# A change to a kernel

A Trainium2 kernel in raw Bass. Each change is traced through the code before it is run; then its result is given, and at the end why.

## The inputs

From the reference program:

~~~python
kernel_name = 'mk_xattn_ffn_d2_seqx_r4_84d180'
~~~

The reference program's inputs, by name, type and shape:

~~~text
x: float32 [2, 1024, 256]
ctx_1024: float32 [2, 154, 256]
mask_Bx1xSxS2_ik1: int32 [2, 1, 1024, 154]
L0_xattn_Wq: float32 [256, 256]
L0_xattn_Wk: float32 [256, 256]
L0_xattn_Wv: float32 [256, 256]
L0_ffn_w1: float32 [1024, 256]
L0_ffn_b1: float32 [1024]
L0_ffn_w2: float32 [256, 1024]
L0_ffn_b2: float32 [256]
L1_xattn_wq: float32 [256, 256]
L1_xattn_wk: float32 [256, 256]
L1_xattn_wv: float32 [256, 256]
L1_xattn_wo: float32 [256, 256]
L1_xattn_bq: float32 [256]
L1_xattn_bk: float32 [256]
L1_xattn_bv: float32 [256]
L1_xattn_bo: float32 [256]
L1_ffn_w1: float32 [1024, 256]
L1_ffn_b1: float32 [1024]
L1_ffn_w2: float32 [256, 1024]
L1_ffn_b2: float32 [256]
~~~

## The kernel

This version passes the check below. Parts that the changes do not touch are left out, as marked.

~~~python
from contextlib import ExitStack
import concourse.bass as bass
from concourse import mybir
ALU = mybir.AluOpType
ACT = mybir.ActivationFunctionType
AX_X = mybir.AxisListType.X
F32 = mybir.dt.float32
F32R = mybir.dt.float32r
BF16 = mybir.dt.bfloat16
F16 = mybir.dt.float16
F8 = mybir.dt.float8e4
I16 = mybir.dt.int16
# ... lines 13 to 15 left out
B, S, D = 2, 1024, 256
NK = 154
KA = P
KR = NK - KA
# ... lines 20 to 24 left out
NBLK = B * S // TB
BPB = S // TB
TPB = TB // P
TPS = S // P
NT = B * S // P
HG = 4
QD = P // HG
NG = H // HG
GF = HG * HD
# ... lines 34 to 41 left out
def layers_kernel(nc, x, ctxT, maskT, ident, groupsel, wq0, wk0T, wv0T, w1_0, b1_0, w2_0, b2_0,
                  wq1T, wk1T, wv1T, wo1T, bq1, bk1, bv1, bo1, w1_1T, b1_1, w2_1T, b2_1, out):
    with ExitStack() as ctx:
# ... lines 45 to 49 left out
        credits = {"pe": [], "act": [], "dve": [], "pool": [], "sp": []}
        credit_of = {}
        def sem(name):
            return ctx.enter_context(nc.semaphore(name))
        def ring(engine, name, n=1):
            s = sem(name)
# ... lines 56 to 68 left out
        gsel = sb("gsel", [P, HG])
# ... lines 70 to 74 left out
        ctx_sb = sb("ctx_sb", [P, DC, B * NK])
        big_r = rounded_view("big_r", [P, 8192])
        big = sb("big", [P, FC * B * S])
# ... lines 78 to 80 left out
        mraw = big[:, 12288:16384].bitcast(I32).rearrange("p (k t) -> p k t", k=2)
# ... lines 82 to 92 left out
        b2e16 = big[:, 8704:8832].bitcast(F16)
        xn3T = big_r[:].rearrange("p (r c t) -> p r c t", r=2, c=DC)
        w1eh = rounded_view("w1eh", [P, DC, F])
        r2 = sb("r2", [P, 5024])
        wq0_sb = r2[:, 0:512].rearrange("p (c d) -> p c d", c=DC)
        wk0_sb = r2[:, 512:1024].rearrange("p (c d) -> p c d", c=DC)
        wv0_sb = r2[:, 1024:1536].rearrange("p (c d) -> p c d", c=DC)
        k0T = r2[:, 1536:2152].rearrange("p (c n) -> p c n", c=DC)
        g0 = r2[:, 2152:2768].rearrange("p (c n) -> p c n", c=DC)
        v0a = r2[:, 2768:3280].rearrange("p (b d) -> p b d", b=B)
        v0r = r2[:, 3280:3792].rearrange("p (b d) -> p b d", b=B)
        probT = r2[:, 3792:4816].rearrange("p (b t) -> p b t", b=2)
        xqT = r2[:, 0:2048].bitcast(BF16).rearrange("p (c n) -> p c n", c=DC)
        yT = r2[:, 0:2048].rearrange("p (b c t) -> p b c t", b=2, c=DC)
        nmax, nbias = sb("nmax", [P, NT]), sb("nbias", [P, NT])
        wmean = sb("wmean", [P, DC])
        qscale, qshift = sb("qscale", [P, NT]), sb("qshift", [P, NT])
        rsum = sb("rsum", [P, NT])
        rinv = sb("rinv", [P, NT])
        r3 = sb("r3", [P, 4096])
        w1q = r3[:, 0:1024].bitcast(BF16).rearrange("p (m d) -> p m d", m=FC)
        w2q = r3[:, 1024:2048].bitcast(BF16).rearrange("p (c f) -> p c f", c=DC)
        probs = r3[:, 2048:3328].rearrange("p (t n) -> p t n", n=KA + QD)
        restT = r3[:, 3328:3584].rearrange("p (b t) -> p b t", b=2)
        hq = r3[:].bitcast(BF16).rearrange("p (b m t) -> p b m t", b=2, m=FC)
        x3 = r3[:].rearrange("p (t d) -> p t d", t=NT)
        r4 = sb("r4", [P, 2048])
        hqi = [a.bitcast(I16).rearrange("p (m t) -> p m t", m=FC) for a in (r4[:], r2[:, 2048:4096])]
        qT = r4[:].rearrange("p (b g t) -> p b g t", b=2, g=NQ)
        w1qT = r4[:, 0:1024].bitcast(BF16).rearrange("p (c f) -> p c f", c=DC)
        w2qT = sb("w2qT", [P, FC, D], BF16)
        xnTh = rounded_view("xnTh", [P, DC, TB])
        xnT = sb("xnT", [P, DC, TB])
        xnTl = sb("xnTl", [P, DC, TB], F32R)
        st = sb("st", [P, 8, TPB // 2, 6])
        ve = sb("ve", [P, NT])
        nmean = sb("nmean", [P, NT])
        rstd = sb("rstd", [P, NT])
        nmr = sb("nmr", [P, NT])
        sw1, rw1 = sb("sw1", [P, FC]), sb("rw1", [P, FC])
        sw2, rw2 = sb("sw2", [P, DC]), sb("rw2", [P, DC])
        s2c, bqc = sb("s2c", [P, DC]), sb("bqc", [P, DC])
        b1c = sb("b1c", [P, FC])
        b2c = sb("b2c", [P, DC])
        rowmax, xmax = sb("rowmax", [P, NT]), sb("xmax", [P, NT])
        sc = sb("sc", [P, 8])
        s1w, b1i = sb("s1w", [P, FC]), sb("b1i", [P, FC])
        hmx, hm8 = sb("hmx", [P, FC, 3]), sb("hm8", [P, FC])
        sc2 = sb("sc2", [P, FC])
        wqh = sb("wqh", [P, DC, D], F32R)
        wk1_sb = sb("wk1_sb", [P, DC, D])
        wql = sb("wql", [P, DC, D], F32R)
        wq1_sb = sb("wq1_sb", [P, DC, NG * P])
        wv1_sb, wo1_sb = sb("wv1_sb", [P, DC, D]), sb("wo1_sb", [P, DC, D])
        bqraw, bkraw = sb("bqraw", [P, NG]), sb("bkraw", [P, NG])
        bq1c, bk1c = sb("bq1c", [P, NQ]), sb("bk1c", [P, NQ])
        bv1c, bo1row, borow = sb("bv1c", [P, DC]), sb("bo1row", [P, D]), sb("borow", [P, D])
        bks = sb("bks", [P, NG])
        ctxr = sb("ctxr", [P, B, DC, QD])
        kz = sb("kz", [P, B, NG, KA + QD])
        vhead = sb("vhead", [P, B, H, QD])
        vpack = sb("vpack", [P, B, NG, QD])
        mask = sb("mask", [P, 2, B * S], U8)
        rden = sb("rden", [P, TPB, H])
        w1el = rounded_view("w1el", [P, DC, F])
        w1e_sb = sb("w1e_sb", [P, DC, F])
        b1e = sb("b1e", [P, FC])
        w2e8 = sb("w2e8", [P, FC, D], F8)
        b2erow = sb("b2erow", [P, D])
        d_k0, d_q0, d_v0, d_f0, d_mask, d_l1, d_w2e, d_f1, stored = (
            sem(n) for n in ("d_k0", "d_q0", "d_v0", "d_f0", "d_mask", "d_l1", "d_w2e", "d_f1", "stored"))
        d_x = [sem(f"d_x{blk}") for blk in range(NBLK)]
        passed = sem("passed")
        raw_zero, pool_const, dve_const = sem("raw_zero"), sem("pool_const"), sem("dve_const")
        warm_ok, g_cent = sem("warm_ok"), sem("g_cent")
        p_k, p_v, p_g, p_ke, p_ve, p_ge = (sem("p_" + n) for n in ("k", "v", "g", "ke", "ve", "ge"))
        w_abs, w_bias, w_s, w_sc, w_rn, w_q, w_T, w_ev = (
            sem("w_" + n) for n in ("abs", "bias", "s", "sc", "rn", "q", "T", "ev"))
        k_zero, k_sel, k_col, k_ctxr, k_mm, kz_act, kz_dve, v_mm, v_bias, v_ev, m_ok, e_w2, e_b2, e_hi, e_lo, wq_hi, wq_lo = (
            sem(n) for n in ("k_zero", "k_sel", "k_col", "k_ctxr", "k_mm", "kz_act", "kz_dve", "v_mm", "v_bias", "v_ev", "m_ok", "e_w2", "e_b2",
                             "e_hi", "e_lo", "wq_hi", "wq_lo"))
        class Norm:
            def __init__(self, n, copier):
                self.n, self.stats, self.nmean = n, sem(f"ln{n}_stats"), sem(f"ln{n}_nmean")
                self.var, self.rstd, self.nmr, self.xn = (sem(f"ln{n}_{s}") for s in ("var", "rstd", "nmr", "xn"))
                self.T = ring("pe", f"ln{n}_T", TPB)
                self.xnT = ring(copier, f"ln{n}_xnT", 2)
                self.xnTl = ring("dve", f"ln{n}_xnTl", 2)
        LN = [Norm(n, "act") for n in range(4)]
        a_rmax, a_nmax, a_rinv, a_scaled, a_scaledv, a_pad = (
            sem("a_" + n) for n in ("rmax", "nmax", "rinv", "scaled", "scaledv", "pad"))
        a_T, a_xT, a_alpha, a_prob, a_PT, a_RT, a_rT, a_mT, a_VR, a_AV, a_x1 = (
            sem("a_" + n) for n in ("T", "xT", "alpha", "prob", "PT", "RT", "rT", "mT", "VR", "AV", "x1"))
        s_chain, s_col, g_T, s_max, g_bc, s_cols, s_in_ok, s_hid_ok = (
            sem(n) for n in ("s_chain", "s_col", "g_T", "s_max", "g_bc", "s_cols", "s_in_ok", "s_hid_ok"))
        b_ia, b_iv, b_T, b_xq, b_xqa, b_xqT, b_xqTv = (sem("b_" + n) for n in ("ia", "iv", "T", "xq", "xqa", "xqT", "xqTv"))
        b_mm, b_h = sem("b_mm"), sem("b_h")
        c_rn, c_rnd, c_hq, c_x2 = sem("c_rn"), sem("c_rnd"), ring("dve", "c_hq", 4), sem("c_x2")
        c_mm, c_y, c_back = ring("pe", "c_mm", 2 * DC), sem("c_y"), sem("c_back")
        q_mm, q_ok, q_bo, x_bo = ring("pe", "q_mm"), sem("q_ok"), sem("q_bo"), sem("x_bo")
        t_qk, t_pv, t_OT, t_aT, t_op = (ring("pe", "t_" + n, c) for n, c in
                                        (("qk", UNITS), ("pv", 4), ("OT", 2), ("aT", 2), ("op", 2)))
        t_exp, t_oT, t_aTe = ring("act", "t_exp", 2), ring("act", "t_oT", 2), sem("t_aTe")
        t_msk, t_rden = sem("t_msk"), sem("t_rden")
        t_attn, t_x3 = ring("dve", "t_attn", 1), ring("dve", "t_x3", 1)
        f_mm, f_h8 = ring("pe", "f_mm", 1), ring("act", "f_h8", 4)
        f_out = ring("pe", "f_out", 2 * TPB)
        f_y16, f_y = ring("dve", "f_y16", 2), ring("dve", "f_y", TPB)
        def held(eng):
            eng.sem_inc(passed, 1)
        def once(w, k):
            return w[:, k, :].rearrange("p (g r f) -> p g r f", r=2, f=GF)[:, :, 0, :]
        def head_of(g, t):
            return 2 * HG * (g // 2) + 2 * t + g % 2
        def rest_exps(blk):
            return exps if blk % 2 else rest_even
        def cols2(i):
            return slice(2 * P * i, 2 * P * (i + 1))
        def turn_bank(i, blk):
            return 4 + 2 * i if blk else 2 + i
        def query_bank(g, blk):
            return 6 + g if blk else 2 + g
        def slot_of(g, t):
            return t ^ g
        def pack_of(g, s):
            return 2 * (g // 2) + ((g % 2) ^ (s % 2))
        def turned_pair(i, blk):
            return ps[:, turn_bank(i, blk), :].rearrange("p (c t) -> p c t", c=DC)
        def out_banks(blk):
            return 4 + DC * (blk % 2)
        def converted(blk, half, by_dve):
            return sum((m in DVE_INT[b]) == by_dve for b in range(blk + 1) for m in range(FC)
                       if b < blk or m < FC // 2 * (half + 1))
        def hidden_bank(u):
            return (1, 3, 6)[u % 2 if u < 4 else (u + 1) % 3]
        def tiles(blk, j=0, n=1):
            return bass.ds(TPB * blk + j, n)
        def tile_stats(ln, blk):
            return st[:, 2 * ln.n + blk % 2].rearrange("p i (e s) -> p (i e) s", s=3)
        def norm_pair_stats(dve, ln, src, t):
            blk, i = t // TPB, t % TPB // 2
            if ln is not LN[0] and blk > 1:
                dve.wait_ge(ln.nmean, blk - 1)
            nc.vector.bn_stats(st[:, 2 * ln.n + blk % 2, i, :], src[:, t:t + 2, :].rearrange("p t d -> p d t")
                               ).then_inc(ln.stats, 1)
        def norm_block_var(dve, ln, blk):
            dve.wait_ge(ln.stats, TPB // 2 * (blk + 1))
            nc.vector.tensor_scalar(ve[:, tiles(blk, 0, TPB)], tile_stats(ln, blk)[:, :, 2], 1.0 / D, LN_EPS, ALU.mult,
                                    ALU.add).then_inc(ln.var, 1)
        def norm_rstd(pool, ln, blk):
            sl = tiles(blk, 0, TPB)
            pool.wait_ge(ln.stats, TPB // 2 * (blk + 1))
            nc.gpsimd.tensor_tensor(nmean[:, sl], tile_stats(ln, blk)[:, :, 1], minus[:], ALU.mult).then_inc(ln.nmean, 1)
            pool.wait_ge(ln.var, blk + 1)
            nc.gpsimd.tensor_tensor(rstd[:, sl], ve[:, sl], mhalf[:], ALU.pow).then_inc(ln.rstd, 1)
            pool.wait_ge(ln.rstd, blk + 1)
            pool.wait_ge(ln.nmean, blk + 1)
            nc.gpsimd.tensor_tensor(nmr[:, sl], nmean[:, sl], rstd[:, sl], ALU.mult).then_inc(ln.nmr, 1)
        def norm_apply(act, ln, src, t, j):
            act.wait_ge(ln.T, done(ln.T, t + 1 - TPB))
            nc.scalar.activation(stage[:, j, :], src[:, bass.ds(t, 1), :], ACT.Identity, bias=nmr[:, bass.ds(t, 1)],
                                 scale=rstd[:, bass.ds(t, 1)]).then_inc(ln.xn, 1)
        def norm_turn(pe, ln, t, j, first=0):
            pe.wait_ge(ln.xn, t + 1)
            pe.wait_ge(ln.xnT, done(ln.xnT, t - 1))
            if ln is LN[3]:
                pe.wait_ge(ln.xnTl, done(ln.xnTl, t - 1))
            for c in range(DC):
                last = nc.tensor.transpose(ps[:, first + j % 2, c * P:(c + 1) * P], stage[:, j, c * P:(c + 1) * P], idf[:])
            last.then_inc(ln.T, 1)
        def turned(j, first=0):
            return ps[:, first + j % 2, 0:DC * P].rearrange("p (c t) -> p c t", c=DC)
        block = ctx.enter_context(nc.Block())
        @block.sync
        def _(sp):
            chunks = "(c p) n -> p c n"
            def row(v):
                return v.rearrange("(a d) -> a d", a=1).partition_broadcast(P)
            def load_x(blk):
                sp.dma_start(x_sb[:, TPB * blk:TPB * (blk + 1), :],
                             x[TB * blk:TB * (blk + 1), :].rearrange("(t p) d -> p t d", p=P)).then_inc(d_x[blk], 16)
            sp.dma_start(ctx_sb[:], ctxT.rearrange(chunks, p=P)).then_inc(d_k0, 16)
            sp.dma_start(wk0_sb, wk0T.rearrange(chunks, p=P)).then_inc(d_k0, 16)
            sp.dma_start(wq0_sb, wq0.rearrange(chunks, p=P)).then_inc(d_q0, 16)
            sp.dma_start(idf[:], ident).then_inc(d_q0, 16)
            load_x(0)
            sp.dma_start(wv0_sb, wv0T.rearrange(chunks, p=P)).then_inc(d_v0, 16)
            sp.dma_start(gsel[:], groupsel).then_inc(d_v0, 16)
            for blk in range(1, NBLK):
                load_x(blk)
            sp.dma_start(w1raw, w1_0.rearrange("(m p) d -> p m d", p=P)).then_inc(d_f0, 16)
# ... lines 284 to 289 stand in the diff
            for w, s in ((wv1_sb, wv1T), (wq1_sb, wq1T)):
                sp.dma_start(w[:], s.rearrange(chunks, p=P)).then_inc(d_l1, 16)
            for c in range(DC):
                for u in range(2):
                    sp.dma_start(wo1_sb[GF * u:GF * (u + 1), c, :],
                                 wo1T.rearrange("(c t u d) n -> c u t d n", c=DC, u=2, d=HD)[c, u]).then_inc(d_l1, 16)
            for w, s in ((bqraw, bq1), (bkraw, bk1)):
                sp.dma_start(w[:], s).then_inc(d_l1, 16)
            for u in range(2):
                for c in range(DC):
                    sp.dma_start(bv1c[GF * u:GF * (u + 1), c:c + 1],
# ... lines 301 to 310 stand in the diff
            sp.dma_start(b2erow[:], row(b2_1)).then_inc(d_f1, 16)
            out_v = out.rearrange("(t p) d -> p t d", p=P)
            with sp.Fori(0, NBLK) as blk:
                sp.wait_ge(f_y, done(f_y, TPB * blk + TPB))
                sp.dma_start(out_v[:, tiles(blk, 0, TPB), :], x3[:, tiles(blk, 0, TPB), :]).then_inc(stored, 16)
            sp.wait_ge(stored, 16 * NBLK)
        @block.tensor
        def _(pe):
            mm = nc.tensor.matmul
            give_credits(pe, "pe")
            def bank(k, n, m=P):
                return ps[0:m, k, 0:n]
            pe.wait_ge(warm_ok, 1)
            for _ in range(4):
                mm(bank(7, TB), warm_t[:, 0:P], warm_t, start=True, stop=True)
            pe.wait_ge(d_k0, 32)
            for m in range(DC):
                for k in range(DC):
                    last = mm(bank(1 + m, B * NK), wk0_sb[:, k, m * P:(m + 1) * P], ctx_sb[:, k, :],
                              start=(k == 0), stop=(k == DC - 1))
            last.then_inc(p_k, 1)
            def turn0(p):
                if p % 2 == 0:
                    pe.wait_ge(d_x[p // 2], 16)
                    if p >= TPB:
                        pe.wait_ge(a_rT, p // 2 - 1)
                pe.wait_ge(a_xT, p)
                for jj in range(2):
                    for c in range(DC):
                        at = P * (2 * c + jj)
                        last = nc.tensor.transpose(ps[:, 0, at:at + P], x_sb[:, 2 * p + jj, c * P:(c + 1) * P], idf[:])
                last.then_inc(a_T, 1)
            def main_values_projection(b):
                if b == 0:
                    pe.wait_ge(d_v0, 32)
                for k in range(DC):
                    last = mm(ps[:, 6, D * b:D * (b + 1)], ctx_sb[:, k, b * NK:b * NK + KA], wv0_sb[:, k, :],
                              start=(k == 0), stop=(k == DC - 1))
                last.then_inc(p_v, 1)
            def packed_values_projection(b):
                if b == 0:
                    pe.wait_ge(k_ctxr, B)
                for k in range(DC):
                    for j in range(TPB):
                        last = mm(ps[QD * j:QD * (j + 1), 7, D * b:D * (b + 1)], ctxr[:, b, k, :], wv0_sb[:, k, :],
                                  start=(k == 0), stop=(k == DC - 1), skip_group_check=True, tile_position=(0, QD * j))
                last.then_inc(p_v, 1)
            def alpha(p):
                if p == 0:
                    pe.wait_ge(p_ge, 1)
                pe.wait_ge(a_xT, p + 1)
                if p > 1:
                    pe.wait_ge(a_prob, 2 * (p - 1))
                for jj in range(2):
                    for k in range(DC):
                        at = 2 * P * (p % 2) + P * jj
                        last = mm(ps[:, 1 + p % 2, NK * jj:NK * (jj + 1)], xnT[:, k, at:at + P],
                                  g0[:, k, NK * (p // TPB):NK * (p // TPB + 1)], start=(k == 0), stop=(k == DC - 1))
                last.then_inc(a_alpha, 1)
            def prob_turn(p):
                pe.wait_ge(a_scaled, p + 1)
                pe.wait_ge(a_scaledv, p + 1)
                if p % 2 == 0 and p:
                    pe.wait_ge(a_mT, p // 2)
                for t in (2 * p, 2 * p + 1):
                    last = nc.tensor.transpose(ps[:, 3, P * (t % TPB):P * (t % TPB + 1)], probs[:, t % (2 * TPB), 0:KA], idf[:])
                last.then_inc(a_PT, 1)
            def rest_turn(b):
                pe.wait_ge(a_xT, min(2 * b + 4, NT // 2))
                for j in range(TPB):
                    last = mm(ps[QD * j:QD * (j + 1), 0, 0:P], probs[:, TPB * (b % 2) + j, KA:KA + QD], idf[:], start=True,
                              stop=True, skip_group_check=True, tile_position=(0, QD * j))
                last.then_inc(a_RT, 1)
            def rest_values0(b):
# ... lines 385 to 389 left out
                for j in range(TPB):
                    row = slice(QD * j, QD * (j + 1))
# ... lines 392 to 399 left out
            def keys_projection(g):
                if g == 0:
                    pe.wait_ge(d_l1, 240)
                pe.wait_ge(a_prob, NT - 2 + 2 * g)
                for k in range(DC):
                    last = mm(bank(1 + g, B * NK), wk1_sb[:, k, g * P:(g + 1) * P], ctx_sb[:, k, :],
# ... lines 406 to 409 left out
            for m in range(DC):
                for k in range(DC):
                    last = mm(bank(4 + m, B * NK), wq0_sb[:, k, m * P:(m + 1) * P], k0T[:, k, :],
                              start=(k == 0), stop=(k == DC - 1))
            last.then_inc(p_g, 1)
            pe.wait_ge(d_q0, 32)
# ... lines 416 to 460 left out
            def values_projection(b):
                for k in range(DC):
                    last = mm(bank(6 + b, D), ctx_sb[:, k, b * NK:b * NK + KA], wv1_sb[:, k, :], start=(k == 0),
                              stop=(k == DC - 1))
                last.then_inc(v_mm, 1)
            def rest_values_projection(b):
                for a in range(2):
                    for k in range(DC):
                        for s in range(HG):
                            pair = [8 * a + 2 * (s ^ (2 * a + (n ^ (s % 2)))) + (n ^ (s % 2)) for n in range(2)]
                            at = 256 + 64 * b + 32 * a
                            last = mm(ps[QD * s:QD * (s + 1), 6, at:at + 32].rearrange("p (n d) -> p n d", d=HD),
# ... lines 473 to 476 left out
                                      tile_position=(0, QD * s))
# ... lines 478 to 495 left out
            for b in range(B):
# ... lines 497 to 501 left out
            for b in range(B):
# ... lines 503 to 592 left out
            def rest_scores(b, blk):
                for g in range(NG):
# ... lines 595 to 597 left out
                    for t in range(HG):
                        row, s = slice(QD * t, QD * (t + 1)), slot_of(g, t)
                        last = mm(ps[QD * s:QD * (s + 1), g, :], kz[row, b, g, KA:KA + QD], qT[row, blk % 2, g // 2, :],
                                  start=True, stop=True, skip_group_check=True, tile_position=(QD * t, QD * s))
                    if g % 2:
                        last.then_inc(t_qk, 1)
            def scores(g, b, blk):
                pe.wait_ge(t_exp, done(t_exp, UNITS * blk + 2 * g + 2))
                for j in range(HG):
                    row = slice(QD * j, QD * (j + 1))
                    m = mm(bank(j, TB), kz[row, b, g, 0:KA], qT[row, blk % 2, g // 2, :], start=True, stop=True)
                    if j % 2:
                        m.then_inc(t_qk, 1)
            def rest_values(blk):
                b = blk // BPB
                for g in range(NG):
                    if g == 2:
                        pe.wait_ge(q_ok, NQ * min(blk + 2, NBLK))
                    for t in range(HG):
                        s = slot_of(g, t)
                        row = slice(QD * s, QD * (s + 1))
                        last = mm(ps[QD * t:QD * (t + 1), 4 + g, :], vpack[row, b, pack_of(g, s), :],
                                  rest_exps(blk)[row, g // 2, g % 2, :], start=(g > 1), stop=(g < 2),
                                  skip_group_check=True, tile_position=(QD * s, QD * t))
                    if g == 1:
                        last.then_inc(t_pv, 1)
            def values(half, blk):
# ... lines 625 to 631 left out
                for g in (2 * half, 2 * half + 1):
                    for j in range(HG):
                        last = mm(ps[QD * j:QD * (j + 1), 4 + g, :], vhead[:, b, head_of(g, j), :],
                                  exps[:, 2 + 2 * g + j // 2, j % 2, :], start=(half == 0), stop=(half == 1),
                                  skip_group_check=True, tile_position=(0, QD * j))
# ... lines 637 to 782 left out
        def _(act):
            give_credits(act, "act")
            act.wait_ge(p_k, 1)
            nc.scalar.copy(k0T, ps[:, 1:1 + DC, 0:B * NK]).then_inc(p_ke, 1)
# ... lines 787 to 791 left out
            def prob(p):
# ... lines 793 to 797 left out
                for t in (2 * p, 2 * p + 1):
                    nc.scalar.activation(probs[:, t % (2 * TPB), 0:NK], ps[:, 1 + p % 2, NK * (t % 2):NK * (t % 2 + 1)],
# ... lines 800 to 811 left out
            nc.scalar.copy(g0, ps[:, 4:4 + DC, 0:B * NK]).then_inc(p_ge, 1)
# ... lines 813 to 816 left out
            nc.scalar.copy(v0a, ps[:, 6, :].rearrange("p (b d) -> p b d", b=B)).then_inc(p_ve, 1)
# ... lines 818 to 822 left out
            nc.scalar.copy(v0r, ps[:, 7, :].rearrange("p (b d) -> p b d", b=B)).then_inc(p_ve, 1)
# ... lines 824 to 836 left out
            act.wait_ge(d_l1, 240)
# ... lines 838 to 846 left out
            for g in range(2):
                nc.scalar.activation(kz[:, :, g, 0:NK], ps[:, 1, 0:B * NK].rearrange("p (b n) -> p b n", b=B),
# ... lines 849 to 852 left out
            act.wait_ge(d_w2e, 16)
# ... lines 854 to 860 left out
            def quantised_input(blk):
                act.wait_ge(b_ia, TPB * blk)
                xb = slice(TPB * blk, TPB * (blk + 1))
                nc.scalar.activation(xq[:, xb, :], xi[:, xb, :], ACT.Relu).then_inc(b_xqa, 1)
            for pair in range(NBLK // 2):
# ... lines 866 to 870 left out
                if pair == 0:
# ... lines 872 to 877 left out
                    for b in range(B):
# ... lines 879 to 881 left out
                    for b in range(B):
                        act.wait_ge(v_mm, B + b + 1)
# ... lines 884 to 1002 left out
            act.wait_ge(d_f1, 48)
# ... lines 1004 to 1013 left out
                for step, n in ((relu, 0), (relu, 1), (relu, 2), (relu, 3), (xn3_hi, 0), (xn3_hi, 1), (relu, 4),
                                (xn3_hi, 2), (xn3_hi, 3), (relu, 5), (relu, 6), (relu, 7)):
                    step(n, blk + 1 if step is xn3_hi else blk)
            for m in range(FC):
                relu(m, NBLK - 1)
        @block.gpsimd
        def _(pool):
            give_credits(pool, "pool")
            nc.gpsimd.memset(warm_t, 0.0).then_inc(warm_ok, 1)
            nc.gpsimd.memset(mhalf[:], -0.5).then_inc(pool_const, 1)
            nc.gpsimd.memset(minus[:], -1.0).then_inc(pool_const, 1)
            nc.gpsimd.memset(shift_c[:], -SHIFT).then_inc(pool_const, 1)
            nc.gpsimd.memset(ctxr[:], 0.0).then_inc(k_zero, 1)
            nc.gpsimd.memset(probs[:, :, NK:KA + QD], 0.0).then_inc(a_pad, 1)
            nc.gpsimd.memset(mraw[:, 1, :], 0).then_inc(raw_zero, 1)
            pool.wait_ge(k_zero, 1)
            pool.wait_ge(d_k0, 32)
            for b in range(B):
                nc.gpsimd.tensor_copy(ctxr[:, b, :, 0:KR], ctx_sb[:, :, b * NK + KA:(b + 1) * NK]).then_inc(k_ctxr, 1)
            pool.wait_ge(pool_const, 2)
            def rstd0(blk):
                sl = tiles(blk, 0, TPB)
                pool.wait_ge(LN[0].var, blk + 1)
                nc.gpsimd.tensor_tensor(rstd[:, sl], ve[:, sl], mhalf[:], ALU.pow).then_inc(LN[0].rstd, 1)
            def scaled_probs(p):
                pool.wait_ge(a_rinv, p + 1)
                pr = probs[:, 2 * p % (2 * TPB), 0:NK]
                nc.gpsimd.tensor_scalar(pr, pr, rinv[:, 2 * p:2 * p + 1], None, ALU.mult).then_inc(a_scaled, 1)
            def rounded_weights(w, r, ms):
                for m in ms:
                    nc.gpsimd.tensor_scalar(w[:, m, :], w[:, m, :], r[:, m:m + 1], RN, ALU.mult, ALU.add).then_inc(w_rn, 1)
            def quantised_weights(q, w, n):
                q, w = (a.rearrange("p a b -> p (a b)") for a in (q, w))
                for i in n:
                    nc.gpsimd.tensor_scalar(q[:, TB * i:TB * (i + 1)], w[:, TB * i:TB * (i + 1)], 1.0, -RN, ALU.mult,
                                            ALU.add).then_inc(w_q, 1)
            rstd0(0)
            nc.gpsimd.memset(vhead[:], 0.0).then_inc(k_zero, 1)
            rstd0(1)
            nc.gpsimd.memset(vpack[:], 0.0).then_inc(k_zero, 1)
            scaled_probs(0)
            rstd0(2)
            scaled_probs(1)
            rstd0(3)
            scaled_probs(2)
            nc.gpsimd.memset(kz[:, :, :, NK:KA + QD], 0.0).then_inc(k_zero, 1)
            pool.wait_ge(k_zero, 4)
            nc.gpsimd.memset(vhead[:, :, :, HD:HD + 1], 1.0).then_inc(k_zero, 1)
            nc.gpsimd.memset(vpack[:, :, :, HD:HD + 1], 1.0).then_inc(k_zero, 1)
            scaled_probs(3)
            pool.wait_ge(w_sc, 1)
            rounded_weights(w1raw, rw1, range(4))
            scaled_probs(4)
            rounded_weights(w1raw, rw1, range(4, FC))
            scaled_probs(5)
            norm_rstd(pool, LN[1], 0)
            pool.wait_ge(w_rn, FC)
            quantised_weights(w1q, w1raw, (0, 1))
            scaled_probs(6)
            quantised_weights(w1q, w1raw, (2, 3))
            scaled_probs(7)
            norm_rstd(pool, LN[1], 1)
            pool.wait_ge(w_sc, 2)
            rounded_weights(w2raw, rw2, range(DC))
            norm_rstd(pool, LN[1], 2)
            norm_rstd(pool, LN[1], 3)
# ... lines 1080 to 1090 stand in the diff
            for k in range(DC):
                pool.wait_ge(wq_hi, k + 1)
                nc.gpsimd.tensor_tensor(
                    wql[:, k, :].rearrange("p (g f) -> p g f", f=GF), once(wq1_sb, k),
                    wqh[:, k, :].bitcast(F32).rearrange("p (g f) -> p g f", f=GF), ALU.subtract).then_inc(wq_lo, 1)
            pool.wait_ge(s_in_ok, 1)
            def biased(blk):
                pool.wait_ge(q_bo, 1)
                pool.wait_ge(LN[2].xn, TPB * (blk + 1))
                pool.wait_ge(t_msk, UNITS * blk + 7)
                for t in range(TPB * blk, TPB * (blk + 1)):
                    nc.gpsimd.tensor_tensor(x_sb[:, t, :], x_sb[:, t, :], borow[:], ALU.add).then_inc(x_bo, 1)
            for blk in range(NBLK):
                norm_rstd(pool, LN[2], blk)
            biased(0)
            pool.wait_ge(c_x2, NBLK)
            pool.wait_ge(d_f1, 48)
            nc.gpsimd.tensor_copy(w1eh[:], w1e_sb[:]).then_inc(e_hi, 1)
            for blk in range(1, NBLK):
                biased(blk)
                norm_rstd(pool, LN[3], blk - 1)
            norm_rstd(pool, LN[3], NBLK - 1)
        @block.vector
        def _(dve):
            chain = [0]
            def link(ins):
                chain[0] += 1
                ins.then_inc(s_chain, 1)
                dve.wait_ge(s_chain, chain[0])
            give_credits(dve, "dve")
            nc.vector.memset(ones_sb[:], 1.0).then_inc(dve_const, 1)
            def norm_stats0(blk):
                dve.wait_ge(d_x[blk], 16)
                for i in range(2):
                    norm_pair_stats(dve, LN[0], x_sb, TPB * blk + 2 * i)
                norm_block_var(dve, LN[0], blk)
            dve.wait_ge(d_q0, 32)
            link(nc.vector.tensor_reduce(wmean[:], wq0_sb, AX_X, ALU.add))
            link(nc.vector.tensor_scalar(wmean[:], wmean[:], -1.0 / D, None, ALU.mult))
            for k in range(DC):
                ins = nc.vector.tensor_scalar(wq0_sb[:, k, :], wq0_sb[:, k, :], wmean[:, k:k + 1], None, ALU.add)
            ins.then_inc(g_cent, 1)
            norm_stats0(0)
            norm_stats0(1)
            nc.vector.tensor_copy(idb[:], idf[:]).then_inc(dve_const, 1)
            dve.wait_ge(d_v0, 32)
            nc.vector.tensor_tensor(hsel[:], gsel[:, 0:2], gsel[:, 2:4], ALU.add).then_inc(k_sel, 1)
            def neg_max(p):
                dve.wait_ge(a_alpha, p + 1)
                pair = slice(2 * p, 2 * p + 2)
                nc.vector.tensor_reduce(nmax[:, pair], ps[:, 1 + p % 2, 0:2 * NK].rearrange("p (j n) -> p j n", j=2), AX_X,
                                        ALU.max, negate=True).then_inc(a_rmax, 1)
                dve.wait_ge(LN[0].rstd, p // 2 + 1)
                dve.wait_ge(a_rmax, p + 1)
                nc.vector.tensor_tensor(nbias[:, pair], nmax[:, pair], rstd[:, pair], ALU.mult).then_inc(a_nmax, 1)
            def sum_inverse(p):
                dve.wait_ge(a_prob, 2 * p + 2)
                pair = slice(2 * p, 2 * p + 2)
                nc.vector.reciprocal(rinv[:, pair], rsum[:, pair]).then_inc(a_rinv, 1)
                dve.wait_ge(a_rinv, p + 1)
                t = 2 * p + 1
                pr = probs[:, t % (2 * TPB), 0:NK]
                nc.vector.tensor_scalar(pr, pr, rinv[:, t:t + 1], None, ALU.mult).then_inc(a_scaledv, 1)
            def add(t):
                dve.wait_ge(a_AV, t + 1)
                nc.vector.tensor_tensor_reduce(out=x_sb[:, t, :], in0=ps[:, 4 + t % TPB, 0:D], in1=x_sb[:, t, :], scale=1.0,
                                               scalar=-3.0e38, op0=ALU.add, op1=ALU.max, accum_out=rowmax[:, t:t + 1]
                                               ).then_inc(a_x1, 1)
            def stats1(t):
                dve.wait_ge(a_x1, t + 2)
                norm_pair_stats(dve, LN[1], x_sb, t)
                if t % TPB:
                    norm_block_var(dve, LN[1], t // TPB)
            def weight_max(w, sw, n):
                f = slice(n * sw.shape[1] // 2, (n + 1) * sw.shape[1] // 2)
                nc.vector.tensor_reduce(sw[:, f], w[:, f, :], AX_X, ALU.max, apply_absolute_value=True).then_inc(w_abs, 1)
            def weight_scale(i, sw, rw):
                dve.wait_ge(w_abs, 2 * i + 2)
# ... lines 1169 to 1174 stand in the diff
            neg_max(1)
            norm_stats0(3)
            sum_inverse(1)
            dve.wait_ge(d_f0, 64)
            weight_max(w1raw, sw1, 0)
            neg_max(2)
            weight_max(w1raw, sw1, 1)
            weight_scale(0, sw1, rw1)
            sum_inverse(2)
            weight_max(w2raw, sw2, 0)
            neg_max(3)
            weight_max(w2raw, sw2, 1)
            weight_scale(1, sw2, rw2)
            sum_inverse(3)
            for p in range(4, NT // 2):
                add(2 * p - 8)
# ... lines 1191 to 1196 stand in the diff
            nc.vector.tensor_tensor(b1i[:], b1c[:], rw1[:], ALU.mult).then_inc(w_bias, 1)
            nc.vector.tensor_tensor(bqc[:], b2c[:], rw2[:], ALU.mult).then_inc(w_bias, 1)
            for t in range(8, NT, 2):
# ... lines 1200 to 1205 stand in the diff
                dve.wait_ge(g_bc, n)
                link(nc.vector.tensor_scalar(sc[:, s:s + 1], ps[:, at, P:P + 1], Q_EPS, 1.0 / 255.0, ALU.max, ALU.mult))
                link(nc.vector.reciprocal(sc[:, s + 1:s + 2], sc[:, s:s + 1]))
            dve.wait_ge(k_sel, 1)
            dve.wait_ge(k_col, 2)
            dve.wait_ge(k_mm, NQ)
            for u in range(2):
                nc.vector.tensor_scalar(kz[:, :, 2 + u, 0:NK], ps[:, 2, 0:B * NK].rearrange("p (b n) -> p b n", b=B),
                                        bk1c[:, 1:2], hsel[:, u:u + 1], ALU.add, ALU.mult).then_inc(kz_dve, 1)
            dve.wait_ge(a_x1, NT)
            dve.wait_ge(LN[1].nmean, NBLK)
            link(nc.vector.tensor_tensor(xmax[:], rowmax[:], nmean[:], ALU.add))
            dve.wait_ge(LN[1].rstd, NBLK)
            link(nc.vector.tensor_tensor(xmax[:], xmax[:], rstd[:], ALU.mult))
            nc.vector.tensor_reduce(sc[:, 0:1], xmax[:], AX_X, ALU.max).then_inc(s_col, 1)
            dve.wait_ge(w_sc, 2)
            spread_max(1, 2, 2)
            nc.vector.tensor_scalar(qscale[:], rstd[:], sc[:, 3:4], None, ALU.mult).then_inc(s_cols, 1)
            dve.wait_ge(LN[1].nmr, NBLK)
            nc.vector.tensor_scalar(qshift[:], nmr[:], sc[:, 3:4], None, ALU.mult).then_inc(s_in_ok, 1)
            def input_int(t):
                nc.vector.tensor_scalar(xi[:, t, :], x_sb[:, t, :], qscale[:, t:t + 1], qshift[:, t:t + 1], ALU.mult,
                                        ALU.add).then_inc(b_iv, 1)
            def quantised_input(blk):
                dve.wait_ge(b_iv, 2 * blk + 2)
                dve.wait_ge(b_ia, 2 * blk + 2)
                xb = slice(TPB * blk, TPB * (blk + 1))
                nc.vector.tensor_scalar(xq[:, xb, :], xi[:, xb, :], 0.0, None, ALU.max).then_inc(b_xq, 1)
            dve.wait_ge(s_cols, 1)
            dve.wait_ge(s_in_ok, 1)
            dve.wait_ge(w_q, 4)
            dve.wait_ge(w_bias, 3)
            input_int(0)
            input_int(1)
            input_int(4)
            quantised_input(0)
            input_int(5)
            quantised_input(1)
            dve.wait_ge(b_T, 2)
            nc.vector.tensor_copy(xqT[:, :, TB:2 * TB], ps[:, 5, :].bitcast(BF16).rearrange("p (c t) -> p c t", c=DC)
                                  ).then_inc(b_xqTv, 1)
            link(nc.vector.tensor_scalar(b1i[:], b1i[:], sc[:, 3:4], RN, ALU.mult, ALU.add))
            link(nc.vector.tensor_scalar(b1i[:], b1i[:], -RN, None, ALU.add))
            dve.wait_ge(e_w2, 1)
            def hidden_max(u, h=0, n=2):
                pair, m = u // FC, u % FC
# ... lines 1252 to 1259 stand in the diff
                    -1.0e38, ALU.add, ALU.max, accum_out=hmx[:, m, pair + h:pair + h + 1]).then_inc(b_h, 1)
            for u in range(2 * FC - 1):
                hidden_max(u)
            hidden_max(2 * FC - 1, 0, 1)
            hidden_max(2 * FC - 1, 1, 1)
            dve.wait_ge(b_h, 2 * FC + 1)
            nc.vector.tensor_scalar(s1w[:], sw1[:], sc[:, 2:3], None, ALU.mult).then_inc(w_bias, 1)
            dve.wait_ge(w_bias, 4)
            link(nc.vector.tensor_reduce(hm8[:], hmx[:], AX_X, ALU.max))
            link(nc.vector.tensor_tensor(hm8[:], hm8[:], s1w[:], ALU.mult))
            nc.vector.tensor_reduce(sc[:, 0:1], hm8[:], AX_X, ALU.max).then_inc(s_col, 1)
            spread_max(2, 0, 4)
            nc.vector.tensor_scalar(sc2[:], s1w[:], sc[:, 5:6], None, ALU.mult).then_inc(s_hid_ok, 1)
            dve.wait_ge(w_T, 3)
            dve.wait_ge(s_hid_ok, 1)
            dve.wait_ge(LN[1].nmr, NBLK)
            def hidden_int(blk, m):
                if blk > 1:
                    dve.wait_ge(c_hq, done(c_hq, 2 * (blk - 2) + 2 * m // FC + 1))
                nc.vector.tensor_scalar(hqi[blk % 2][:, m, :], hid[:, m, TB * blk:TB * (blk + 1)], sc2[:, m:m + 1], None,
                                        ALU.mult).then_inc(c_rnd, 1)
            def quantised(blk, half):
                dve.wait_ge(c_rnd, converted(blk, half, True))
                dve.wait_ge(c_rn, converted(blk, half, False))
                dve.wait_ge(c_mm, done(c_mm, DC * (blk - 1)))
                ms = slice(FC // 2 * half, FC // 2 * (half + 1))
                nc.vector.tensor_scalar(hq[:, blk % 2, ms, :], hqi[blk % 2][:, ms, :], 0.0, None, ALU.max
                                        ).then_inc(c_hq, 1)
            def scaled(blk):
                if blk > 1:
                    dve.wait_ge(c_back, blk - 1)
                for c in range(DC):
                    dve.wait_ge(c_mm, done(c_mm, DC * blk + c + 1))
                    nc.vector.tensor_scalar(yT[:, blk % 2, c, :], ps[:, out_banks(blk) + c, :], bqc[:, c:c + 1],
                                            s2c[:, c:c + 1], ALU.add, ALU.mult).then_inc(c_y, 1)
            def added(blk):
                dve.wait_ge(c_back, blk + 1)
                xb = x_sb[:, tiles(blk, 0, TPB), :]
                nc.vector.tensor_tensor(xb, xb, ps[:, out_banks(blk):out_banks(blk) + DC, :].rearrange("p b (j d) -> p (b j) d", d=D), ALU.add
                                        ).then_inc(c_x2, 1)
            def stats2(blk):
                dve.wait_ge(c_x2, blk + 1)
                for i in range(2):
                    norm_pair_stats(dve, LN[2], x_sb, TPB * blk + 2 * i)
                norm_block_var(dve, LN[2], blk)
            def xn_lo(i, blk):
                dve.wait_ge(LN[2].xnT, done(LN[2].xnT, 2 * blk + i + 1))
                nc.vector.tensor_tensor(xnTl[:, :, cols2(i)], turned_pair(i, blk), xnTh[:, :, cols2(i)].bitcast(F32),
                                        ALU.subtract).then_inc(LN[2].xnTl, 1)
            def masked(u, blk):
                es = rest_exps(blk) if u < 2 else exps
                dve.wait_ge(t_exp, done(t_exp, UNITS * blk + u + 1))
                nc.vector.scalar_tensor_tensor(
                    out=es[:, u], in0=es[:, u], scalar=CAP,
                    in1=mask[:, 1 if u < 2 else 0, TB * blk:TB * (blk + 1)].unsqueeze(1).broadcast_to((P, 2, TB)),
                    op0=ALU.min, op1=ALU.mult).then_inc(t_msk, 1)
            def norm_den(half, blk):
                hs = slice(H // 2 * half, H // 2 * (half + 1))
                o = ps[:, 4 + 2 * half:6 + 2 * half, :].rearrange("p b (j h q) -> p (b j) h q", j=2, q=QD)
                dve.wait_ge(t_OT, done(t_OT, 2 * blk + half + 1))
                nc.vector.reciprocal(rden[:, :, hs], o[:, :, :, HD]).then_inc(t_rden, 1)
                dve.wait_ge(t_rden, 2 * blk + half + 1)
                dve.wait_ge(t_aT, done(t_aT, 2 * (blk - 1) + half + 1))
                nc.vector.tensor_tensor(attn[:, :, P * half:P * (half + 1)].rearrange("p j (h d) -> p j h d", d=HD),
                                        o[:, :, :, 0:HD],
# ... lines 1325 to 1429 left out
            dve.wait_ge(d_f1, 48)
# ... lines 1431 to 1439 left out
def kernel(x, ctx_1024, mask_Bx1xSxS2_ik1, L0_xattn_Wq, L0_xattn_Wk, L0_xattn_Wv, L0_ffn_w1, L0_ffn_b1, L0_ffn_w2,
# ... lines 1441 to 1452 left out
    inputs = {
        "x": np.asarray(x).reshape(B * S, D),
        "ctxT": np.asarray(ctx_1024).reshape(B * NK, D).T,
        "maskT": np.asarray(mask_Bx1xSxS2_ik1).reshape(B, S, NK).transpose(2, 0, 1).reshape(NK, B * S),
        "ident": np.eye(P, dtype=np.float32),
        "groupsel": np.tile(np.kron(np.eye(HG, dtype=np.float32), np.ones((HD, 1), np.float32)), (2, 1)),
# ... lines 1459 to 1469 left out
    out = nc.dram_tensor("out", (B * S, D), F32, kind="ExternalOutput").ap()
    layers_kernel(nc, *aps, out)
    r = run_bass_kernel_spmd(nc, [inputs], core_ids=[0])
    return r.results[0]["out"].reshape(B, S, D)
~~~

## The check

Each version is built for the chip and then run in the instruction-level simulator with its race detector on. The run must end, and the outputs must be finite and agree with the reference within bounds. A version can fail by a data race, a semaphore race, a deadlock, NaN or inf, wrong values, a read of memory that it has not written, or a refusal by the build. The simulator fills memory that was never written with NaN and refuses most reads of bytes that still belong to an earlier tile. The race detector takes semaphore waits and drains, with what follows from them, as order. Queue order serves between TensorE's matmuls and transposes, except in the row-tile case below; on another engine it does not order a compute instruction's write after an earlier compute instruction's read, whatever the distance. It also counts as data races, when nothing orders them, two engines on one PSUM bank and 32-partition quadrant, reads included; two matmuls from different row tiles of one tiling mode into one bank and quadrant; and two Pool instructions in which different Q7 cores both read or both write the same 16 partitions, the cores being counted from each operand's start partition. A wait on an engine's compute instruction covers its earlier compute instructions. Most reads of SBUF or PSUM bytes last written under another tensor's name are refused, padding included.

## Change 1, to the kernel above

~~~diff
--- before.py
+++ after.py
@@ -284,6 +284,10 @@
             sp.dma_start(w2raw, w2_0.rearrange("(c p) f -> p c f", p=P)).then_inc(d_f0, 16)
             sp.dma_start(b1c[:], b1_0).then_inc(d_f0, 16)
             sp.dma_start(b2c[:], b2_0.rearrange("(c p) -> p c", p=P), allow_slow_non_contiguous=True).then_inc(d_f0, 16)
+            sp.dma_start(mraw[:, 0, :], maskT[0:KA, :]).then_inc(d_mask, 16)
+            sp.wait_ge(raw_zero, 1)
+            for j in range(HG):
+                sp.dma_start(mraw[QD * j:QD * j + KR, 1, :], maskT[KA:NK, :]).then_inc(d_mask, 16)
             for k in range(DC):
                 sp.dma_start(wk1_sb[:, k, :].rearrange("p (g f) -> p g f", f=GF), wk1T[k * P:(k + 1) * P, :].rearrange(
                     "p (g r f) -> p g r f", r=2, f=GF)[:, :, 0, :]).then_inc(d_l1, 16)
@@ -301,10 +305,6 @@
                                  bv1.rearrange("(c t u d o) -> c u t d o", c=DC, u=2, d=HD, o=1)[c, u],
                                  allow_slow_non_contiguous=True).then_inc(d_l1, 16)
             sp.dma_start(bo1row[:], row(bo1)).then_inc(d_l1, 16)
-            sp.dma_start(mraw[:, 0, :], maskT[0:KA, :]).then_inc(d_mask, 16)
-            sp.wait_ge(raw_zero, 1)
-            for j in range(HG):
-                sp.dma_start(mraw[QD * j:QD * j + KR, 1, :], maskT[KA:NK, :]).then_inc(d_mask, 16)
             sp.dma_start(w2e, w2_1T.rearrange("(m p) d -> p m d", p=P)).then_inc(d_w2e, 16)
             sp.dma_start(w1e_sb[:], w1_1T.rearrange(chunks, p=P)).then_inc(d_f1, 16)
             sp.dma_start(b1e[:], b1_1).then_inc(d_f1, 16)
@@ -1080,11 +1080,6 @@
             pool.wait_ge(b_xq, 2)
             pool.wait_ge(w_rn, FC + DC)
             quantised_weights(w2q, w2raw, range(4))
-            def masks(k):
-                nc.gpsimd.tensor_scalar(mask[:, k, :], mraw[:, k, :], 0, 0, ALU.is_equal, ALU.is_equal).then_inc(m_ok, 1)
-            pool.wait_ge(d_mask, 16 * (1 + HG))
-            masks(0)
-            masks(1)
             pool.wait_ge(d_l1, 240)
             for k in range(DC):
                 nc.gpsimd.tensor_copy(wqh[:, k, :].rearrange("p (g f) -> p g f", f=GF), once(wq1_sb, k)).then_inc(wq_hi, 1)
@@ -1169,6 +1164,9 @@
                 nc.vector.tensor_scalar(sw[:], sw[:], Q_EPS, 1.0 / 127.0, ALU.max, ALU.mult).then_inc(w_s, 1)
                 dve.wait_ge(w_s, i + 1)
                 nc.vector.reciprocal(rw[:], sw[:]).then_inc(w_sc, 1)
+            def masks(k, h, n=1):
+                t = slice(B * S // 2 * h, B * S // 2 * (h + n))
+                nc.vector.tensor_scalar(mask[:, k, t], mraw[:, k, t], 0, None, ALU.not_equal).then_inc(m_ok, 1)
             neg_max(0)
             norm_stats0(2)
             sum_inverse(0)
@@ -1191,6 +1189,9 @@
                 add(2 * p - 7)
                 neg_max(p)
                 stats1(2 * p - 8)
+                if p > 5:
+                    dve.wait_ge(d_mask, 16)
+                    masks(0, p - 6)
                 sum_inverse(p)
             nc.vector.memset(hmx[:, :, 2], -1.0e38).then_inc(w_bias, 1)
             dve.wait_ge(w_sc, 2)
@@ -1200,6 +1201,9 @@
                 add(t)
                 add(t + 1)
                 stats1(t)
+                if t == 10:
+                    dve.wait_ge(d_mask, 16 * (1 + HG))
+                    masks(1, 0, 2)
             def spread_max(n, at, s):
                 dve.wait_ge(g_T, n)
                 nc.vector.tensor_reduce(sc[0:1, 1:2], ps[0:1, at, 0:P], AX_X, ALU.max).then_inc(s_max, 1)
@@ -1252,8 +1256,8 @@
                 dve.wait_ge(b_mm, u + h + 1)
                 if u == 3:
                     dve.wait_ge(w_q, 8)
-                if u in (6, 7):
-                    dve.wait_ge(m_ok, u - 5)
+                if u == 6:
+                    dve.wait_ge(m_ok, 3)
                 nc.vector.tensor_scalar(
                     hid[:, m, TB * (2 * pair + h):TB * (2 * pair + h + n)],
                     ps[:, hidden_bank(u) + h:hidden_bank(u) + h + n, :].rearrange("p h t -> p (h t)"), b1i[:, m:m + 1],
~~~

### Trace

1. The hunks, in order.
 - SP, first hunk: the five `maskT` loads and `sp.wait_ge(raw_zero, 1)` now follow the `b2c` load and precede the `wk1_sb` loads. They touch `mraw` (int32 view of `big[:, 12288:16384]`), `d_mask` and `raw_zero`.
 - SP, second hunk: the same lines leave their place after `bo1row`.
 - Pool: `masks(0)`, `masks(1)` and the wait `d_mask >= 16 * (1 + HG)` go.
 - DVE, first hunk: a new `masks(k, h, n=1)`, a `tensor_scalar` with `ALU.not_equal` into `mask[:, k, t]`, incrementing `m_ok`.
 - DVE, pair loop: for `p > 5`, a wait `d_mask >= 16` and `masks(0, p - 6)`.
 - DVE, `t` loop: at `t == 10`, a wait `d_mask >= 16 * (1 + HG)` and `masks(1, 0, 2)`.
 - `hidden_max`: waits `m_ok >= 1` and `>= 2` at `u` 6 and 7 become `m_ok >= 3` at `u == 6`.

2. SP order and deadlock. Does the earlier `sp.wait_ge(raw_zero, 1)` hold up something that `raw_zero` needs? The producer is `nc.gpsimd.memset(mraw[:, 1, :], 0).then_inc(raw_zero, 1)`, the seventh memset in Pool's stream. No printed wait precedes it: `pool.wait_ge(k_zero, 1)` and `pool.wait_ge(d_k0, 32)` come after. The loads of `x`, `w1raw` and the rest are already issued by SP before its wait. `d_l1` comes later, but the memset does not depend on it. No cycle here.

3. Are the bytes of `mraw` used by someone else at the new time? The loads had no wait on any consumer in the old place, only `raw_zero`, so a queue position further forward removes no semaphore edge: SP's preceding lines between the two places are DMA issues without a printed wait. The memset of half `k=1` is ordered before the four partial loads by `raw_zero`. Half `k=0` is filled whole by `maskT[0:KA, :]`, 128 partitions by 2048. The views on lines 78 to 80 and 82 to 92 are left out; nothing printed names another writer of `big[:, 12288:16384]` before the hidden layer.

4. Shapes of the new DVE work. `B * S` is 2048, `NT` is 16, so `p` runs 4, 5, 6, 7. At `p = 6`, `masks(0, 0)` takes `t = 0:1024`; at `p = 7`, `masks(0, 1)` takes `1024:2048`. In the loop `8, 10, 12, 14`, `t == 10` occurs once and `masks(1, 0, 2)` takes `0:2048` of half 1. The whole mask is written. `m_ok` ends at 1 + 1 + 1 = 3, matching `m_ok >= 3`.

5. Values and operands. The old pair was `(x == 0) == 0`, which is 1 for nonzero and 0 for zero. `not_equal` to 0 gives the same. The input is int32 in SBUF, converted to fp32 inside VectorE; a nonzero integer stays nonzero. The uint8 output is in SBUF, with one tensor input, so the rule on two inputs in different quadrants does not arise. The operand is legal for VectorE.

6. Overwrite of `mraw` by the hidden layer. `hid[:, 6, ...]` and `hid[:, 7, ...]` fit `big` columns 12288:14336 and 14336:16384 if `hid` is the view its size suggests; its definition is left out. The first write there would be `hidden_max(6)`, then 7. Does the read by `masks` finish first? `dve.wait_ge(m_ok, 3)` at `u == 6` covers all three reads, on the same queue before 7. This edge also covers the later read of `mask` in `masked`, so the read-after-write on DVE is ordered by a semaphore and not by queue order. Closed.

7. Removed Pool lines. Pool loses its wait on `d_mask`; what follows waits on `d_l1` at 240 and on `wq_hi`, and reads neither `mraw` nor `mask`. Neighbouring `quantised_weights(w2q, ...)` retains its waits on `b_xq` and `w_rn`.

8. The count on `d_mask`. Five DMAs increment it by 16 each: `mraw[:, 0, :]` first, then for `j` 0 to 3 the rows `32j : 32j + 26` of half 1. Total 80, and `16 * (1 + HG)` is 80, so the wait at `t == 10` requires all five to have landed. The wait at `p = 6` is `d_mask >= 16`. Is 16 reached only by the first load?

9. Testing that. Between the first load and the other four SP executes only `sp.wait_ge(raw_zero, 1)`. Pool's memset gives that and says nothing of the first load. So all five can be in flight together. The Trainium skill's page "DMA: Bandwidth & Descriptors" says each of up to 16 engines posts its own increment, that HWDGE makes the unused part of the 16 at once, that completion is not FIFO per issuing engine, and that two in-flight DMAs sharing a semaphore let a wait pass before the earlier has landed.
 - Numbers: the destination rows of each small load number 26. If the slowest dimension is 26 on both sides, k is 13, and 3 of the 16 are posted immediately by the sequencer. Four loads give 12 at once, and 4 more completions from any of the engines bring the count to 16 while some engine of the first load is still writing.
 - Without that arithmetic, one small load's full 16 would also meet the wait.
 Thus `d_mask >= 16` can be met by different increments, and it does not establish that `mraw[:, 0, :]` is complete.

10. Does some other edge order the first load before `masks(0, 0)`? DVE has by then waited on `d_f0 >= 64`, which counts the four loads issued ahead of the mask load, and says nothing about it. `d_x`, `d_q0` and `d_v0` are also earlier loads. Chains through `a_alpha`, `a_AV` and `a_prob` lead to the layer's data; no printed wait on them concerns `d_mask`. The `d_mask >= 80` wait comes only after both reads of half 0.

11. Is the partial wait the kernel's usual form? The printed DMA waits read full totals: `d_k0` 32 for two loads, `d_f0` 64 for four, `d_l1` 240 for fifteen, `d_f1` 48 for three, and `d_x` has one semaphore per block. The new wait is the only printed one below its semaphore's total while further increments may be in flight.

12. Weighing. Coverage, values, the `m_ok` count and the overwrite close. The fault is the wait at `p = 6` and `p = 7` for 16 of 80 on a semaphore that five unordered DMAs increment. The ambiguity exists in the program's structure on every schedule; a stale read of `mraw[:, 0, :]` is its possible consequence, so the semaphore race ranks ahead of the data race. The forecast is that the check stops on `d_mask`, as a semaphore race.

Verdict before the run: it fails with a semaphore race (chance of passing: 10 in 100).

### Result

The version failed with a semaphore race.

~~~text
SemaphoreRace: DVE (I-2718) waits for semaphore $104 d_mask >= 16, which can be met by SP (I-66) (incremented it to 16) and also by SP (I-71) (incremented it to 80): on hardware the wait may pass after either.
~~~

## Trying a fix

Step 9 found it: I-2718 is the `d_mask >= 16` wait before `masks(0, p - 6)`; I-66 reaches 16, I-71 reaches 80, fitting the five unordered loads. A repair must count all five; waiting for 80 there needs no new semaphore and no SP stall.

~~~diff
--- before.py
+++ after.py
@@ -1191,5 +1191,5 @@
                 stats1(2 * p - 8)
                 if p > 5:
-                    dve.wait_ge(d_mask, 16)
+                    dve.wait_ge(d_mask, 16 * (1 + HG))
                     masks(0, p - 6)
                 sum_inverse(p)
~~~

At 80 every increment printed for `d_mask` is counted, so none is left to be mistaken for another. The wait at `t == 10` asks for the same total and becomes redundant but harmless. The added dependence on `raw_zero` cannot close a cycle in the printed code, because Pool's memset has no wait before it. The remaining risk is a second fault behind this one, such as a left-out user of `mraw`'s columns in `big`. Chance of passing: 87 in 100.

The patched version passed the check.

The pass confirms the cure: with 80 counted, no increment of `d_mask` is left over. It adds more order than needed, because `masks(0, ...)` now waits for four loads into half 1 that it does not read; that overlap is given up. The sentence before the run that a repair must count all five is too strict: a semaphore of its own for the first load would remove the ambiguity as well. The wait at `t == 10` repeats the same total and could be cut, though no run tested that. The patched version was not run on a chip.

## Why change 1 failed

The deciding rule comes from the Trainium skill's DMA page: loads in flight on one semaphore can fill a count before the earlier one has landed. Where a wait counts loads, an increment that it does not count is safe only if it is ordered after the wait or after the increments that the wait counted. The four loads into half 1 were ordered after neither.

In the passing kernel the same loads shared `d_mask`, but the printed wait was `16 * (1 + HG)`, the whole total.

The result on a chip could be wrong, since `masks(0, ...)` could read rows not yet landed; the skill page measured stale partitions from such sharing. That is not run for this kernel.

The trace in hindsight. The forecast was right, and step 9 decided it. Its arithmetic recounts: 154 − 128 = 26 rows, and, if the slowest dimension is 26 on both sides, k = 13, 3 posted at once per load, 12 for four. Steps 3 and 6 rest on left-out view definitions, and step 2, like the fix's argument about `raw_zero`, does not see the body of `give_credits`. The pass names no second fault; the stale read of step 12 is a consequence of this one, and the patched version lacks it.

To carry over. When a wait for all of several DMA loads is split so that compute can start after some of them, check whether the smaller count can be met by the other loads in flight; if so, give the early loads their own semaphore, order the other loads after that wait or after the increments that it counts, or wait for the whole total and give up the early start.
